# A change to a kernel

A Trainium2 kernel in raw Bass. Each change is traced through the code before it is run; then its result is given, and at the end why.

## The inputs

The reference program's inputs, by name, type and shape:

~~~text
L0_attn_hidden_states: float32 [1, 2048, 128]
L0_attn_Wq: float32 [128, 128]
L0_attn_Wk: float32 [128, 128]
L0_attn_Wv: float32 [128, 128]
L0_attn_Wg: float32 [128, 128]
L0_attn_Wo: float32 [128, 128]
L0_attn_lepe_w: float32 [128, 1, 5]
L0_attn_lepe_b: float32 [128]
L0_ffn_Wqkv: float32 [6, 128, 3072]
L0_ffn_q_scale: float32 [6, 64]
L0_ffn_k_scale: float32 [6, 64]
L0_ffn_Wo: float32 [6, 1024, 128]
L0_ffn_ln_g: float32 [6, 128]
L0_ffn_ln_b: float32 [6, 128]
L0_ffn_W1: float32 [6, 128, 682]
L0_ffn_b1: float32 [6, 682]
L0_ffn_W2: float32 [6, 341, 128]
L0_ffn_b2: float32 [6, 128]
~~~

## The kernel

This version passes the check below. Parts that the changes do not touch are left out, as marked.

~~~python
from contextlib import ExitStack
import concourse.bass as bass
import numpy as np
from concourse import mybir
F32 = mybir.dt.float32
F32R = mybir.dt.float32r
BF16 = mybir.dt.bfloat16
ALU = mybir.AluOpType
ACT = mybir.ActivationFunctionType
AX = mybir.AxisListType
P = 128
S = 2048
D = 128
T = 256
G = S // T
C = T // P
NCH = S // P
T1 = 512
G1 = S // T1
C1 = T1 // P
W = 32
NW = P // W
DEPTH = 6
N = DEPTH * G
H = 16
DH = 64
HALF = DH // 2
HQ = 4
HP = H // 2
INNER = H * DH
F = 341
FT = [(0, 128), (128, 128), (256, 85)]
KEYS = 2 * W
H1, DK = 8, 16
KLEPE = 5
NEG = -1e25
TINY = 1e-24
LN_EPS = 1e-5
QK_SCALE = 8.0
LG, LB, B1A, B1G, B2 = 0, 1, 2, 5, 8
VB, KB, QB = 0, 1, 2
HIGH = ("whv_done", "whk_done", "whq_done")
LOW = ("wlv_done", "wlk_done", "wlq_done")
PTB, WO, NORM, FF = 4, 5, 6, 7
SCHEDULE = """a_vs0 a_v0 a_vs1 b_lnq a_sqy0 a_sqx0 b_rcq a_v1 a_mx0 a_rot0 a_x0 a_my0 b_sub0 b_rq w_h1 b_scale0 a_sqy1
    b_max0 c_xs b_exp0 a_mx1 a_rot1 a_y0 c_xb b_nrm0 c_zsq a_sqx1 a_halo a_xs+1 a_my1 c_rs b_sum0 b_s0 b_scale1
    a_lnk b_rqt b_s1 a_sqy2 a_x1 b_pto0 b_sub1 c_zh a_rh a_y1 c_wo c_zl b_s2 c_mu b_s3 c_var a_norm0 a_x2 b_pto1
    a_rl a_rck a_y2 b_pt0 b_exp1 a_rot2 a_sqx2 b_max1 b_oto0 c_zn a_mx2 a_my2 b_sum1 c_gelu0 b_pt1 b_att0 b_nrm1
    b_att1 c_h0 w_l0 a_sp0 a_rot3 a_kn0 w_h0 a_xh+1 a_sp1 b_wo a_kn1 a_xl+1 a_x3 a_sqy3 b_pto2 a_y3 b_pt2 c_hm0
    c_h1 a_mx3 a_my3 w_l1 b_att2 c_hm1 c_gelu1 b_xb a_sqx3 b_pt3 c_h2 b_pto3 c_hm2 a_norm1 c_gelu2 b_att3 c_wh
    c_wl w_h2 c_fin c_down w_l2 b_oto1""".split()
LAG = {"w": 0, "a": 0, "b": 1, "c": 2}
EARLY = """a_xs0 a_xh0 a_xl0 a_halo0 a_v0 a_vs0 a_v1 a_vs1 a_x0 a_y0 a_mx0 a_my0 a_sqy0 a_sqx0 a_rot0
    a_x1 a_y1 a_mx1 a_my1 a_sqy1 a_sqx1 a_rot1 a_norm0 a_sum0 a_rck0 a_lnk0 a_rh0 a_rl0 a_sp0 a_sp1 a_kn0 a_kn1""".split()
def part(token):
    name, plus = (token[:-2], 1) if token.endswith("+1") else (token, 0)
    return name.rstrip("0123456789"), int(name[-1]) if name[-1].isdigit() else 0, LAG[token[0]] - plus
def run(parts, tail):
    for it in range(-1, N + 2):
        for name, i, lag in map(part, SCHEDULE):
            early = it == lag and name + str(i) in EARLY
            if name in parts and 0 <= it - lag < N and not early:
                parts[name](it - lag, i)
        if it >= N:
            for g in range(G - 2) if it == N else (G - 2, G - 1):
                tail(g)
def constants():
    f32 = np.float32
    t = np.arange(S, dtype=f32)
    half = np.arange(0, DH, 2, dtype=f32)
    inv_freq = (f32(1.0) / f32(10000.0) ** (half / f32(DH))).astype(f32)
    freqs = (t[:, None] * inv_freq[None, :]).astype(f32)
    base = ((half + f32(0.4 * DH)) / f32(1.4 * DH)).astype(f32)
    scale = (base[None, :] ** ((t - S // 2) / (W // 2)).astype(f32)[:, None]).astype(f32)
    cos, sin = np.cos(freqs), np.sin(freqs)
    per_token = [cos * scale, sin * scale, cos / scale, sin / scale]
    rope = np.stack([np.concatenate([a.T] * HQ, 0) for a in per_token], 1).astype(f32)
    rope = np.ascontiguousarray(rope.reshape(P, 4, G, T).transpose(2, 0, 1, 3))
    both = lambda a: np.concatenate([a, a], 1)
    inv1 = (f32(1.0) / f32(10000.0) ** (np.arange(0, DK, 2, dtype=f32) / f32(DK))).astype(f32)
    fr1 = (t[:, None] * inv1[None, :]).astype(f32)
    c1, s1 = both(np.cos(fr1)), both(np.sin(fr1))
    s1[:, :DK // 2] *= -1
    rope1 = np.stack([c1, s1], 1).astype(f32).reshape(NCH, P, 2, DK).transpose(1, 0, 2, 3)
    a = np.arange(P) % W
    kk = np.arange(KEYS)
    seen = (kk[None, :] >= a[:, None]) & (kk[None, :] <= a[:, None] + W)
    first = seen & ~((np.arange(P)[:, None] < W) & (kk[None, :] < W))
    mask = np.where(np.stack([first, seen, np.roll(first, W, 0)], 1), 0.0, NEG)
    ind = np.zeros((P, W), f32)
    sel = np.zeros((P, HQ, P), f32)
    for hq in range(HQ):
        ind[hq * W:(hq + 1) * W, hq] = 1
        for q in range(HQ):
            sel[W * q + hq, q, hq * W:(hq + 1) * W] = 1
# ... lines 96 to 105 left out
def program(nc, a):
    with ExitStack() as ctx:
        def sb(name, shape, dt=F32):
            return ctx.enter_context(nc.sbuf_tensor(name, shape, dt))
        def sem(name):
            return ctx.enter_context(nc.semaphore(name))
        ps = ctx.enter_context(nc.psum_tensor("ps", [P, 8, 512], F32))
        XA = sb("XA", [P, 1 + S])
        XB = sb("XB", [P, 1 + 2 * T])
# ... lines 115 to 122 left out
        vecc = sb("vecc", [P, 2, 9])
        Kt = sb("Kt", [P, 2, HQ, T])
        Kb = sb("Kb", [P, HP, T])
        Kh = sb("Kh", [P, HP, W])
        Qtb = sb("Qtb", [P, 2, 2, HQ, T])
        UV = sb("UV", [P, 2, 4, 2 * T])
        sq = sb("sq", [P, 2, 2, 2 * T])
        xs = sb("xs", [P, T])
        xh = sb("xh", [P, 2, T], F32R)
        xl = sb("xl", [P, 2, T], F32R)
        raw = sb("raw", [P, 3 * INNER])
        w1raw = sb("w1raw", [P, 2 * F])
        Vs = sb("Vs", [P, 2, C, 512])
        V2 = sb("V2", [P, 2, 4 * C, 512])
        E = sb("E", [P, C, HP, 2, KEYS])
        PT = sb("PT", [P, HP, P])
        OT = sb("OT", [P, C, HP, P])
        R = sb("R", [P, 2, T])
        Rh = sb("Rh", [P, T], F32R)
        Rl = sb("Rl", [P, T], F32R)
        rq = sb("rq", [P, C, HQ, HQ])
        mx = sb("mx", [P, C, H])
        rs = sb("rs", [P, C, H])
        ri = sb("ri", [P, C, H])
        zs = sb("zs", [P, T])
        zr = sb("zr", [P, T])
        zh = sb("zh", [P, T], F32R)
        zl = sb("zl", [P, T], F32R)
        hid = sb("hid", [P, 3, T])
        mask = sb("mask", [P, 3, KEYS], BF16)
        identb = sb("identb", [P, P], BF16)
        ident = sb("ident", [P, P])
        ind = sb("ind", [P, W])
        sel = sb("sel", [P, HQ, P], F32R)
        mean = sb("mean", [P, P])
        cen = sb("cen", [P, P])
        ln256 = sb("ln256", [P, 1])
        eps = sb("eps", [P, 1])
        zq = hid[:, 0, :]
        hf = D // 2
        V2flat = V2[:, :, :, :].rearrange("p a w n -> p (a w n)")
        xt = V2flat[:, 0:S].rearrange("p (c n) -> p c n", c=NCH)
        xn = V2flat[:, S:2 * S].rearrange("p (c n) -> p c n", c=NCH)
        wc = V2flat[:, 2 * S:2 * S + KLEPE * D].rearrange("p (i n) -> p i n", i=KLEPE)
        lrow = V2flat[:, 2 * S + KLEPE * D:2 * S + 2 * KLEPE * D].rearrange("p (i n) -> p i n", i=KLEPE)
        xr = raw[:, 0:S].rearrange("p (c n) -> p c n", c=NCH)
        Qt = Qtb[:, 0, :, :, :]
        Qb = Qtb[:, 1, :, :, :].rearrange("p h j t -> p (h j) t")
        Qflat = Qtb[:, :, :, :, :].rearrange("p a h j t -> p (a h j t)")
        qT = Qflat[:, 0:S]
        wb = Qflat[:, S:S + 5 * P]
        kvs = Qflat[:, S + 5 * P:S + 6 * P]
        ksb = Qflat[:, S + 6 * P:S + 7 * P]
        blk = Qflat[:, S + 7 * P:S + 8 * P]
        lw = Qflat[:, S + 8 * P:S + 8 * P + KLEPE + 1]
        ksum = Qflat[:, S + 8 * P + 8:S + 8 * P + 9]
        vsum = Qflat[:, S + 8 * P + 9:S + 8 * P + 10]
        xsum = Qflat[:, S + 8 * P + 10:S + 8 * P + 11]
        seq = Qflat[:, S + 8 * P + 11:S + 8 * P + 12]
        rope1 = rope[:, 1, :, :].rearrange("p i t -> p (i t)")[:, 0:NCH * 2 * DK].rearrange("p (c a n) -> p c a n", c=NCH, a=2)
        stats = E[:, 0, 0:4, :, :].rearrange("p j r n -> p (j r n)")[:, 0:6 * NCH].rearrange("p (c n) -> p c n", c=NCH)
        mv = E[:, 0, 4:8, :, :].rearrange("p j r n -> p (j r n)")[:, 0:2 * NCH].rearrange("p (c n) -> p c n", c=NCH)
        rstd1 = OT[:, 0, 0, 0:NCH]
        Eflat = E[:, :, :, :, :].rearrange("p c j r k -> p (c j r k)")
        den, mix = Eflat[:, 0:T1], Eflat[:, T1:2 * T1]
        o1 = [Eflat[:, (2 + i) * T1:(3 + i) * T1] for i in range(2)]
        sqf = sq[:, :, :, :].rearrange("p a b n -> p (a b) n")
        Kst = Kt[:, :, :, :].rearrange("p h q t -> p (h q) t")
        SEMS = """const_in x_in b1_in scratch_out out_done
            bn_done mv_done rs1_done xn_done xT_done qkv1_done u1_done qk1_done v1_done kv_done kvs_done
            qT_done xsum_done wc_done dn_done nm_done cp_done gt_done dv_done rd_done t1_done t2_done o1_done y1_done x1_done memset_done pool_set sel_done
            tab_in w_in w1_in veca_in wo_in w2_in vecc_in whv_done whk_done whq_done wlv_done wlk_done wlq_done w1h_done w1l_done xa_done xs_done xh_done xl_done
            vproj_done vs_done v2_in v2_halo k_in q_in proj_done sq_done mul_done rot_done norm_done rc_done ln_done r_done
            rh_done rl_done rkb_done khat_done k_halo rqt_done rq_done s_done e_done m_done sub_done p_done rs_done
            ri_done pt_done pts_done pn_done o_done ots_done wo_done xb_done cb_done z_act mu_done
            zsq_done var_done zln_done rstd_done zn_done zb_done zh_done zl_done h_done gelu_done hm_done w2_done
            fin_done fin_sum""".split()
        s = {name: sem(name) for name in SEMS}
        block = ctx.enter_context(nc.Block())
        @block.sync
        def _(e):
            e.dma_start(xt, a["x"].rearrange("(c p) n -> p c n", p=P)).then_inc(s["x_in"], 16)
            for dst, src in ((ident[:, :], a["c_ident"]), (Kst[:, 0:3, P:P + KEYS], a["c_mask"]),
                             (ind[:, :], a["c_ind"]), (Kst[:, 0:HQ, 0:P], a["c_sel"])):
                e.dma_start(dst, src).then_inc(s["const_in"], 16)
            for i, name in enumerate(("Wq", "Wk", "Wv", "Wg", "Wo")):
                e.dma_start(wb[:, i * P:(i + 1) * P], a[name]).then_inc(s["b1_in"], 16)
            e.dma_start(blk, a["c_blk"]).then_inc(s["b1_in"], 16)
            e.dma_start(lw, a["lepe"]).then_inc(s["b1_in"], 16)
            e.dma_start(lrow, a["lrow"]).then_inc(s["b1_in"], 16)
            e.dma_start(rope1, a["c_rope1"]).then_inc(s["b1_in"], 16)
            def weights_a(l):
                if l:
                    for low in LOW:
                        e.wait_ge(s[low], l)
                    e.wait_ge(s["mul_done"], (l - 1) * G * 16)
                e.dma_start(raw[:, :], a["Wqkv"][l]).then_inc(s["w_in"], 16)
                e.dma_start(veca[:, l % 2, :], a["veca"][l]).then_inc(s["veca_in"], 16)
            def weights_b(l):
                if l:
                    e.wait_ge(s["wo_done"], l * G * C)
                e.dma_start(wo[:, :, :], a["Wo2"][l]).then_inc(s["wo_in"], 16)
            def weights_c(l):
                if l:
                    e.wait_ge(s["w1l_done"], l)
                    e.wait_ge(s["xa_done"], l * G)
                e.dma_start(w1raw[:, :], a["W1"][l]).then_inc(s["w1_in"], 16)
                e.dma_start(vecc[:, l % 2, :], a["vecc"][l]).then_inc(s["vecc_in"], 16)
            def weights_d(l):
                if l:
                    e.wait_ge(s["w2_done"], l * G)
                e.dma_start(w2[:, :, :], a["W2"][l]).then_inc(s["w2_in"], 16)
            def tables(m):
                if m:
                    e.wait_ge(s["tab_in"], m * 16)
                if m == 1:
                    e.wait_ge(s["u1_done"], 3 * NCH)
                if m >= 2:
                    e.wait_ge(s["mul_done"], (m - 1) * 16)
                e.dma_start(rope[:, m % 2, :, :], a["c_rope"][m % G]).then_inc(s["tab_in"], 16)
            def windows(m):
                e.wait_ge(s["vs_done"], m * 4 + 4)
                if m:
                    e.wait_ge(s["v2_halo"], m * 32)
                if m >= 2:
                    e.wait_ge(s["o_done"], (m - 1) * C)
                for r in range(2):
                    for w in range(NW):
                        e.dma_start(V2[r * DH + W:(r + 1) * DH, m % 2, C * w:C * w + C, :],
                                    Vs[w * W:(w + 1) * W, r, :, :]).then_inc(s["v2_in"], 16)
                    for w in range(NW - 1):
                        e.dma_start(V2[r * DH:r * DH + W, m % 2, C * w + C:C * w + 2 * C, :],
                                    Vs[w * W:(w + 1) * W, r, :, :]).then_inc(s["v2_in"], 16)
                    e.dma_start(V2[r * DH:r * DH + W, m % 2, 1, :], Vs[P - W:P, r, 0, :]).then_inc(s["v2_in"], 16)
            def halo(m):
                e.wait_ge(s["v2_in"], (m + 1) * 256)
                if m:
                    e.wait_ge(s["o_done"], (m - 1) * C + 1)
                for r in range(2):
                    e.dma_start(V2[r * DH:r * DH + W, 1 - m % 2, 0, :],
                                V2[r * DH + W:(r + 1) * DH, m % 2, 4 * C - 1, :]).then_inc(s["v2_halo"], 16)
            def keys(m):
                e.wait_ge(s["khat_done"], m * 2 + 2)
                e.wait_ge(s["k_halo"], m + 1)
                if m:
                    e.wait_ge(s["s_done"], m * C)
                for hq in range(HQ):
                    for half in range(2):
                        p0, j0 = hq // 2 * DH + half * W, hq % 2 * HQ
                        e.dma_start(Kb[p0:p0 + W, j0:j0 + HQ, :],
                                    Kt[hq * W:(hq + 1) * W, half, :, :]).then_inc(s["k_in"], 16)
            def queries(m):
                e.wait_ge(s["rot_done"], m * 8 + 8)
                if m:
                    e.wait_ge(s["s_done"], m * C)
                for hq in range(HQ):
                    for half in range(2):
                        p0, j0 = hq // 2 * DH + half * W, hq % 2 * HQ
                        e.dma_start(Qb[p0:p0 + W, j0:j0 + HQ, :],
                                    Qt[hq * W:(hq + 1) * W, half, :, :]).then_inc(s["q_in"], 16)
            weights_a(0)
            weights_b(0)
            weights_c(0)
            weights_d(0)
            tables(0)
            tables(1)
            keys(0)
            e.wait_ge(s["x1_done"], G1)
            e.dma_start(a["scratch"].rearrange("(c p) n -> p c n", p=P), xt).then_inc(s["scratch_out"], 16)
            e.wait_ge(s["scratch_out"], 16)
            for m in range(N):
                l, g = m // G, m % G
                if 0 < m < N - 1:
                    tables(m + 1)
                if g == 1 and l:
                    weights_b(l)
                if g == 2 and l:
                    weights_d(l)
                windows(m)
                if m:
                    keys(m)
                queries(m)
                halo(m)
                if g == 0 and l + 1 < DEPTH:
                    weights_a(l + 1)
                if g == 2 and l + 1 < DEPTH:
                    weights_c(l + 1)
            for low in LOW:
                e.wait_ge(s[low], DEPTH)
            e.dma_start(xr, a["scratch"].rearrange("(c p) n -> p c n", p=P)).then_inc(s["scratch_out"], 16)
            out = a["out"].rearrange("(c p) n -> p c n", p=P)
            for g in range(G):
                e.wait_ge(s["fin_sum"], g + 1)
                e.dma_start(out[:, g * C:(g + 1) * C, :], xr[:, g * C:(g + 1) * C, :]).then_inc(s["out_done"], 16)
            e.wait_ge(s["out_done"], 16 * G)
        @block.tensor
        def _(e):
            def mm(out, lhsT, rhs, start=True, stop=True, **kw):
                return e.matmul(out, lhsT, rhs, start=start, stop=stop, **kw)
            def mm3(out, hi, lo, mh, ml, start=True, stop=True):
                mm(out, hi, mh, start, False)
                mm(out, lo, mh, False, False)
                return mm(out, hi, ml, False, stop)
            e.wait_ge(s["const_in"], 64)
            e.wait_ge(s["memset_done"], 5)
            for g in range(G1):
                for c in range(C1):
                    e.wait_ge(s["xn_done"], g * C1 + c + 1)
                    ins = e.transpose(ps[:, g, c * P:(c + 1) * P], xn[:, g * C1 + c, :], ident[:, :])
                ins.then_inc(s["xT_done"], 1)
            e.wait_ge(s["b1_in"], 16 * 9)
            def kv_sums(c):
                e.wait_ge(s["qk1_done"], c + 1)
                e.wait_ge(s["v1_done"], c + 1)
                b = c % 2
                k_t = UV[:, b, 1, P:2 * P]
                mm(ps[:, 2, 0:P + 1], k_t, sqf[:, b, 0:P + 1], c == 0, c == NCH - 1)
                if c >= 4 and c % 2 == 0:
                    e.wait_ge(s["qT_done"], c // 2 - 1)
                e.transpose(ps[:, 4 + (c // 2) % 2, (c % 2) * P:(c % 2 + 1) * P], UV[:, b, 1, 0:P],
                            ident[:, :]).then_inc(s["kv_done"], 1)
            e.wait_ge(s["xa_done"], G)
            for c in range(NCH):
                if c >= 2:
                    e.wait_ge(s["u1_done"], 3 * (c - 1))
# ... lines 348 to 350 left out
                if c >= 1:
                    kv_sums(c - 1)
            kv_sums(NCH - 1)
            e.wait_ge(s["xsum_done"], 1)
            mm(ps[:, 2, P + 1:P + 2], wb[:, 2 * P:3 * P], xsum).then_inc(s["kv_done"], 1)
            e.wait_ge(s["u1_done"], 3 * NCH)
            e.wait_ge(s["v1_done"], NCH)
            def a_v(m, c):
                xs = slice(c * P, (c + 1) * P)
                if c == 0:
                    e.wait_ge(s["xl_done"], m + 1)
                if c == 0 and m % G == 0:
                    e.wait_ge(s["wlv_done"], m // G + 1)
                for r in range(2):
                    if c == 1:
                        e.wait_ge(s["vs_done"], m * 4 + r + 1)
                    elif m and r == 0:
                        e.wait_ge(s["sq_done"], m * 8)
                    elif m:
                        e.wait_ge(s["mul_done"], m * 16)
                    cols = slice(VB * INNER + r * 512, VB * INNER + (r + 1) * 512)
                    mm3(ps[:, r, :], xh[:, m % 2, xs], xl[:, m % 2, xs], wh[:, cols], wl[:, cols]).then_inc(s["vproj_done"], 1)
            def project(m, p, half):
                for i in range(2):
                    c0 = (KB if p < 2 else QB) * INNER + half * 512 + (2 * (p % 2) + i) * P
                    ins = mm3(ps[:, half, i * T:(i + 1) * T], wh[:, c0:c0 + P], wl[:, c0:c0 + P], xh[:, m % 2, :],
                              xl[:, m % 2, :])
                ins.then_inc(s["proj_done"], 1)
            def a_x(m, p):
                if p % 2 == 0 and m % G == 0:
                    e.wait_ge(s[LOW[KB + p // 2]], m // G + 1)
                if p == 0:
                    e.wait_ge(s["vs_done"], m * 4 + 3)
                elif p == (3 if m else 2):
                    e.wait_ge(s["khat_done"], m * 2 + 1)
                else:
                    e.wait_ge(s["sq_done"], m * 8 + 2 * p)
                project(m, p, 0)
            def a_y(m, p):
                if p == 0:
                    e.wait_ge(s["vs_done"], m * 4 + 4)
                elif p == (3 if m else 2):
                    e.wait_ge(s["khat_done"], m * 2 + 2)
                else:
                    e.wait_ge(s["mul_done"], m * 16 + 4 * p)
                project(m, p, 1)
# ... lines 397 to 408 left out
            def a_sp(m, b):
                e.wait_ge(s["rl_done"], m + 1)
                if b == 0:
                    e.wait_ge(s["sq_done"], m * 8 + (6 if m else 4))
                else:
                    e.wait_ge(s["mul_done"], m * 16 + (12 if m else 8))
                for i in range(2):
                    out = ps[:, b, i * T:(i + 1) * T]
                    mm(out, sel[:, 2 * b + i, :], Rh[:, :], True, False)
                    ins = mm(out, sel[:, 2 * b + i, :], Rl[:, :], False, True)
                ins.then_inc(s["rkb_done"], 1)
            def b_rqt(n, _):
                e.wait_ge(s["r_done"], n * 2 + 2)
                for c in range(C):
                    ins = e.transpose(ps[:, NORM, T + c * P:T + (c + 1) * P], R[:, 1, c * P:(c + 1) * P], ident[:, :])
                ins.then_inc(s["rqt_done"], 1)
            def b_s(n, i):
                c, heads = i // 2, range(i % 2 * HQ, i % 2 * HQ + HQ)
                if n == 0 and i == 0:
                    e.wait_ge(s["x1_done"], G1)
                chosen = 0 if n % G == 0 and c == 0 else 1
                if i % 2 == 0:
# ... lines 431 to 497 left out
            def b_wo(n, _):
                out_proj(n, 0)
            def c_wo(j, _):
                out_proj(j, 1)
            def c_mu(j, _):
                e.wait_ge(s["z_act"], j * 2 + 2)
                mm(ps[:, WO, 0:T], cen[:, :], zs[:, :]).then_inc(s["mu_done"], 1)
            def c_var(j, _):
                e.wait_ge(s["zsq_done"], j + 1)
                mm(ps[:, WO, T:2 * T], mean[:, :], zq[:, :]).then_inc(s["var_done"], 1)
# ... lines 508 to 520 left out
            def c_down(j, _):
                e.wait_ge(s["hm_done"], j * 3 + 3)
                if j % G == 0:
                    e.wait_ge(s["w2_in"], j // G * 16 + 16)
                for i, (_, width) in enumerate(FT):
                    ins = mm(ps[:, FF, 0:T], w2[0:width, i, :], hid[0:width, i, :], i == 0, i == 2)
                ins.then_inc(s["w2_done"], 1)
# ... lines 528 to 530 left out
                    e.wait_ge(s["fin_sum"], g - 1)
                else:
                    e.wait_ge(s["sq_done"], N * 8)
                    e.wait_ge(s["mul_done"], N * 16)
                for c in range(C):
                    ins = e.transpose(ps[:, g % 2, c * P:(c + 1) * P], XA[:, 1 + g * T + c * P:1 + g * T + (c + 1) * P],
                                      ident[:, :])
                ins.then_inc(s["fin_done"], 1)
            def tokens_of(g):
                return slice(1 + g * T1, 1 + (g + 1) * T1)
            def m_sums(g):
                e.wait_ge(s["kvs_done"], 4)
                e.wait_ge(s["qT_done"], NCH // 2)
                if g:
                    e.wait_ge(s["dv_done"], g)
                mm(ps[:, 2, :], ksb, qT[:, g * T1:(g + 1) * T1]).then_inc(s["dn_done"], 1)
                if g:
                    e.wait_ge(s["t1_done"], g)
                mm(ps[:, 5, :], kvs, qT[:, g * T1:(g + 1) * T1]).then_inc(s["nm_done"], 1)
            def m_conv(g):
                e.wait_ge(s["wc_done"], 1)
                if g:
                    e.wait_ge(s["t2_done"], g)
                for k, i in enumerate((2, 0, 1, 3, 4)):
                    lo, hi = max(0, 2 - i - g * T1), min(T1, S + 2 - i - g * T1)
                    x0 = 1 + g * T1 + i - 2
                    ins = mm(ps[:, 3, lo:hi], wc[:, i, :], XA[:, x0 + lo:x0 + hi], k == 0, k == KLEPE - 1,
                             skip_group_check=True)
                ins.then_inc(s["cp_done"], 1)
            def m_gate(g):
                if g:
                    e.wait_ge(s["o1_done"], g)
                mm(ps[:, 4, :], wb[:, 3 * P:4 * P], XA[:, tokens_of(g)]).then_inc(s["gt_done"], 1)
            def m_out(g):
                e.wait_ge(s["o1_done"], g + 1)
                if g:
                    e.wait_ge(s["x1_done"], g)
                for c in range(C1):
                    ins = mm(ps[:, 7, c * P:(c + 1) * P], o1[g % 2][:, c * P:(c + 1) * P], wb[:, 4 * P:5 * P])
                ins.then_inc(s["y1_done"], 1)
            a_v(0, 0)
            m_conv(0)
            m_sums(0)
            a_v(0, 1)
            m_gate(0)
            m_sums(1)
            a_x(0, 0)
            a_y(0, 0)
            m_out(0)
            m_conv(1)
            m_gate(1)
            m_sums(2)
            a_x(0, 1)
            a_y(0, 1)
            m_out(1)
            m_conv(2)
            m_gate(2)
            m_sums(3)
            a_norm(0, 0)
            m_out(2)
            m_conv(3)
            e.wait_ge(s["sel_done"], 4)
            a_sp(0, 0)
            a_sp(0, 1)
            m_gate(3)
            m_out(3)
            run({"a_v": a_v, "a_x": a_x, "a_y": a_y, "a_norm": a_norm, "a_sp": a_sp, "b_rqt": b_rqt, "b_s": b_s, "b_pt": b_pt,
                 "b_att": b_att, "b_wo": b_wo, "c_wo": c_wo, "c_mu": c_mu, "c_var": c_var, "c_h": c_h,
                 "c_down": c_down}, tail)
        @block.vector
        def _(e):
            e.memset(mean[:, :], 1.0 / D).then_inc(s["memset_done"], 1)
            e.memset(XA[:, 0:1], 0.0).then_inc(s["memset_done"], 1)
            e.memset(XB[:, 0:1], 0.0).then_inc(s["memset_done"], 1)
            e.memset(sqf[:, 0:2, P:P + 1], 1.0).then_inc(s["memset_done"], 1)
            e.memset(seq, float(S)).then_inc(s["memset_done"], 1)
            e.wait_ge(s["x_in"], 16)
            for c in range(NCH):
                e.bn_stats(stats[:, c, :], xt[:, c, :]).then_inc(s["bn_done"], 1)
            for c in range(NCH):
                e.wait_ge(s["bn_done"], c + 1)
                e.bn_aggr(mv[:, c, :], stats[:, c, :]).then_inc(s["mv_done"], 1)
            e.wait_ge(s["mv_done"], NCH)
            e.tensor_scalar(rstd1, mv[:, :, 1], LN_EPS, None, ALU.add).then_inc(s["mv_done"], 1)
            e.wait_ge(s["rs1_done"], 2)
            for c in range(NCH):
                e.tensor_scalar(xn[:, c, :], xt[:, c, :], mv[:, c, 0:1], rstd1[:, c:c + 1], ALU.subtract,
                                ALU.mult).then_inc(s["xn_done"], 1)
            e.wait_ge(s["const_in"], 64)
            e.tensor_copy(sel[:, :, :], Kst[:, 0:HQ, 0:P]).then_inc(s["sel_done"], 1)
            e.tensor_copy(mask[:, :, :], Kst[:, 0:3, P:P + KEYS]).then_inc(s["sel_done"], 1)
            e.tensor_copy(identb[:, :], ident[:, :]).then_inc(s["sel_done"], 1)
            e.tensor_scalar(cen[:, :], ident[:, :], -1.0 / D, None, ALU.add).then_inc(s["sel_done"], 1)
            for g in range(G1):
                e.wait_ge(s["xT_done"], g + 1)
                e.tensor_copy(XA[:, 1 + g * T1:1 + (g + 1) * T1], ps[:, g, :]).then_inc(s["xa_done"], 2)
            e.wait_ge(s["b1_in"], 16 * 9)
            hd = DK // 2
            for c in range(NCH):
                e.wait_ge(s["qkv1_done"], c + 1)
                if c >= 2:
                    e.wait_ge(s["qk1_done"], c - 1)
                src = ps[:, c % 2, 0:2 * P].rearrange("p (h d) -> p h d", d=DK)
                u = UV[:, c % 2, 0, 0:2 * P].rearrange("p (h d) -> p h d", d=DK)
                v = UV[:, c % 2, 0, 2 * P:4 * P].rearrange("p (h d) -> p h d", d=DK)
                tab = lambda i, d0, d1: rope1[:, c, i:i + 1, d0:d1].broadcast_to([P, 2 * H1, d1 - d0])
                e.tensor_tensor(u, src, tab(0, 0, DK), ALU.mult).then_inc(s["u1_done"], 1)
# ... lines 638 to 642 left out
                e.tensor_tensor(UV[:, c % 2, 1, 0:2 * P], UV[:, c % 2, 0, 0:2 * P], UV[:, c % 2, 0, 2 * P:4 * P],
                                ALU.add).then_inc(s["qk1_done"], 1)
            e.wait_ge(s["kv_done"], NCH + 1)
            e.tensor_scalar(ksum, ps[:, 2, P:P + 1], float(DK) ** -0.5, None, ALU.mult).then_inc(s["kvs_done"], 1)
            e.tensor_copy(vsum, ps[:, 2, P + 1:P + 2]).then_inc(s["kvs_done"], 1)
# ... lines 648 to 650 left out
            def m_ratio(g):
                e.wait_ge(s["dv_done"], g + 1)
                e.reciprocal(den, den).then_inc(s["rd_done"], 1)
                e.wait_ge(s["nm_done"], g + 1)
                e.wait_ge(s["rd_done"], g + 1)
                e.scalar_tensor_tensor(mix, ps[:, 5, :], vsum, den, ALU.add, ALU.mult).then_inc(s["t1_done"], 1)
            def m_mix(g):
                e.wait_ge(s["cp_done"], g + 1)
                e.wait_ge(s["t1_done"], g + 1)
                e.scalar_tensor_tensor(mix, ps[:, 3, :], lw[:, KLEPE:KLEPE + 1], mix, ALU.add, ALU.add).then_inc(s["t2_done"], 1)
                e.wait_ge(s["gt_done"], g + 1)
                e.wait_ge(s["t2_done"], g + 1)
                if g >= 2:
                    e.wait_ge(s["y1_done"], g - 1)
                e.tensor_tensor(o1[g % 2], ps[:, 4, :], mix, ALU.mult).then_inc(s["o1_done"], 1)
            def m_add(g):
                e.wait_ge(s["y1_done"], g + 1)
                xg = xt[:, g * C1:(g + 1) * C1, :]
                e.tensor_tensor(xg, ps[:, 7, :].rearrange("p (c n) -> p c n", c=C1), xg, ALU.add).then_inc(s["x1_done"], 1)
            def multiply(m, p, half):
                side, l = p // 2, m // G
                for i in range(2):
                    slot, table = ((0, 0), (1, 1), (2, 1), (3, 0))[2 * half + i]
                    t0 = (2 if side == 0 else 0) + table
                    e.scalar_tensor_tensor(UV[:, p % 2, slot, :].rearrange("p (i t) -> p i t", i=2),
# ... lines 676 to 678 left out
                                           ALU.mult).then_inc(s["mul_done"], 1)
            def a_mx(m, p):
                if p == 0:
                    e.wait_ge(s["tab_in"], m * 16 + 16)
                if p == 0 and m % G == 0:
                    e.wait_ge(s["veca_in"], m // G * 16 + 16)
                if m or p >= 2:
                    e.wait_ge(s["rot_done"], m * 8 + 2 * p - 2)
                e.wait_ge(s["proj_done"], m * 8 + 2 * p + 1)
                multiply(m, p, 0)
            def a_my(m, p):
                e.wait_ge(s["sq_done"], m * 8 + 2 * p + 1)
                multiply(m, p, 1)
            def clamp(step, side):
                e.wait_ge(s["norm_done"], step * 2 + side + 1)
                if step and side == 0:
                    e.wait_ge(s["rl_done"], step)
                elif step:
                    e.wait_ge(s["rqt_done"], step)
                e.tensor_scalar(R[:, side, :], ps[:, NORM, side * T:(side + 1) * T], TINY, None,
                                ALU.max).then_inc(s["rc_done"], 1)
            def a_rck(m, _):
                clamp(m, 0)
            def b_rcq(n, _):
                clamp(n, 1)
            def a_kn(m, b):
                e.wait_ge(s["rkb_done"], m * 2 + b + 1)
                e.wait_ge(s["rot_done"], m * 8 + 2 * b + 2)
                k = Kt[:, :, 2 * b:2 * b + 2, :]
                r = ps[:, b:b + 1, :].rearrange("p o (i t) -> p o i t", i=2)
                e.tensor_tensor(k, r.broadcast_to([P, 2, 2, T]), k, ALU.mult).then_inc(s["khat_done"], 1)
            def b_rq(n, _):
                e.wait_ge(s["rqt_done"], n + 1)
                rqt = ps[:, NORM, T:T + C * P].rearrange("p (c q r) -> p c r q", c=C, q=HQ)
                e.tensor_scalar(rq[:, :, :, :], rqt[:, :, 0:HQ, :], QK_SCALE, None, ALU.mult).then_inc(s["rq_done"], 1)
            def heads(x):
                return x.rearrange("p j r k -> p (j r) k")
# ... lines 716 to 724 left out
            def b_max(n, c):
                e.wait_ge(s["e_done"], n * C + c + 1)
                e.tensor_reduce(mx[:, c], heads(E[:, c]), AX.X, ALU.max).then_inc(s["m_done"], 1)
            def b_sum(n, c):
                e.wait_ge(s["p_done"], n * C + c + 1)
                e.tensor_reduce(rs[:, c], heads(E[:, c]), AX.X, ALU.add).then_inc(s["rs_done"], 1)
                e.wait_ge(s["rs_done"], n * C + c + 1)
                e.reciprocal(ri[:, c], rs[:, c]).then_inc(s["ri_done"], 1)
# ... lines 733 to 742 left out
            def b_xb(n, _):
                residual(n, 0)
            def c_xb(j, _):
                residual(j, 1)
            def c_zn(j, _):
                e.wait_ge(s["rstd_done"], j + 1)
                if j % G == 0:
                    e.wait_ge(s["vecc_in"], j // G * 16 + 16)
                e.scalar_tensor_tensor(zs[:, :], ps[:, WO, 0:T], vecc[:, j // G % 2, LG:LG + 1], zr[:, :], ALU.mult,
                                       ALU.mult).then_inc(s["zn_done"], 1)
            def c_hm(j, i):
                width = FT[i][1]
                e.wait_ge(s["gelu_done"], j * 3 + i + 1)
                e.scalar_tensor_tensor(hid[0:width, i, :], ps[0:width, FF, T:2 * T],
                                       vecc[0:width, j // G % 2, B1A + i:B1A + i + 1], hid[0:width, i, :], ALU.add,
                                       ALU.mult).then_inc(s["hm_done"], 1)
            def c_fin(j, _):
                e.wait_ge(s["w2_done"], j + 1)
                e.wait_ge(s["xs_done"], min(j + 2, N) * 2)
                x0 = 1 + j % 2 * T
                e.scalar_tensor_tensor(XA[:, j % G * T + 1:j % G * T + T + 1], ps[:, FF, 0:T],
                                       vecc[:, j // G % 2, B2:B2 + 1], XB[:, x0:x0 + T], ALU.add,
                                       ALU.add).then_inc(s["xa_done"], 1)
            def tail(g):
                e.wait_ge(s["scratch_out"], 32)
                e.wait_ge(s["fin_done"], g + 1)
                xg = xr[:, g * C:(g + 1) * C, :]
                e.tensor_tensor(xg, ps[:, g % 2, 0:T].rearrange("p (c n) -> p c n", c=C), xg, ALU.add).then_inc(s["fin_sum"], 1)
            m_ratio(0)
            m_mix(0)
            m_ratio(1)
            a_mx(0, 0)
            a_my(0, 0)
            m_add(0)
            m_mix(1)
            m_ratio(2)
            a_mx(0, 1)
            a_my(0, 1)
            m_add(1)
            m_mix(2)
            m_ratio(3)
            a_rck(0, 0)
            m_add(2)
            a_kn(0, 0)
            a_kn(0, 1)
            m_mix(3)
            m_add(3)
            run({"a_mx": a_mx, "a_my": a_my, "a_rck": a_rck, "b_rcq": b_rcq, "a_kn": a_kn, "b_rq": b_rq, "b_scale": b_scale,
                 "b_max": b_max, "b_sum": b_sum, "b_xb": b_xb, "c_xb": c_xb, "c_zn": c_zn,
                 "c_hm": c_hm, "c_fin": c_fin}, tail)
        @block.scalar
        def _(e):
            def act(out, in_, f=ACT.Copy, **kw):
                return e.activation(out, in_, f, **kw)
            def logarithm_and_exponential():
                e.preload_act_table_set("natural_log_exp_and_others")
            logarithm_and_exponential()
            e.wait_ge(s["mv_done"], NCH + 1)
            act(rstd1, rstd1, ACT.Ln).then_inc(s["rs1_done"], 1)
            e.wait_ge(s["rs1_done"], 1)
            act(rstd1, rstd1, ACT.Exp, scale=-0.5).then_inc(s["rs1_done"], 1)
            e.wait_ge(s["memset_done"], 5)
            e.wait_ge(s["pool_set"], 2)
            def high_parts(i):
                o = slice(i * INNER, (i + 1) * INNER)
                act(wh[:, o], raw[:, o]).then_inc(s[HIGH[i]], 1)
            e.wait_ge(s["w_in"], 16)
            for i in range(3):
                high_parts(i)
            e.wait_ge(s["xa_done"], G)
            act(Eflat[:, 0:S], XA[:, 1:1 + S], accum_out=xsum).then_inc(s["xsum_done"], 1)
            def q_transposed(pr):
                e.wait_ge(s["kv_done"], 2 * pr + 2)
                act(qT[:, pr * 2 * P:(pr + 1) * 2 * P], ps[:, 4 + pr % 2, 0:2 * P]).then_inc(s["qT_done"], 1)
            for c in range(NCH):
                e.wait_ge(s["qkv1_done"], c + 1)
                if c >= 2:
                    e.wait_ge(s["kv_done"], c - 1)
                act(sqf[:, c % 2, 0:P], ps[:, 6 + c % 2, 0:P]).then_inc(s["v1_done"], 1)
                if c >= 3 and c % 2 == 1:
                    q_transposed(c // 2 - 1)
            q_transposed(NCH // 2 - 1)
            e.wait_ge(s["w1_in"], 16)
            act(w1h[:, :], w1raw[:, :]).then_inc(s["w1h_done"], 1)
            def w_h(k, i):
                l = k // G + 1
                if k % G == G - 1 and l < DEPTH:
                    e.wait_ge(s["w_in"], l * 16 + 16)
# ... lines 831 to 835 left out
            def c_wh(j, _):
                l = j // G + 1
                if j % G == G - 1 and l < DEPTH:
                    e.wait_ge(s["w1_in"], l * 16 + 16)
                    e.wait_ge(s["h_done"], j * 3 + 3)
                    act(w1h[:, :], w1raw[:, :]).then_inc(s["w1h_done"], 1)
            def a_xs(m, _):
                x0 = m % G * T
                e.wait_ge(s["xa_done"], m + 1)
                if m:
                    e.wait_ge(s["xl_done"], m)
                act(xs[0:hf, :], XA[0:hf, x0 + 1:x0 + 1 + T]).then_inc(s["xs_done"], 1)
                act(xs[hf:, :], XA[hf:, x0:x0 + T]).then_inc(s["xs_done"], 1)
            def a_xh(m, _):
                e.wait_ge(s["xs_done"], m * 2 + 2)
                if m >= 2:
                    e.wait_ge(s["proj_done"], (m - 1) * 8)
                act(xh[:, m % 2, :], xs[:, :]).then_inc(s["xh_done"], 1)
            def a_halo(m, _):
                if m % G:
                    e.wait_ge(s["k_in"], m * 128)
                    e.wait_ge(s["s_done"], (m - 1) * C + 1)
                    act(Kh[:, :, :], Kb[:, :, T - W:]).then_inc(s["k_halo"], 1)
            def a_vs(m, c):
                if c == 0 and m:
                    e.wait_ge(s["v2_in"], m * 256)
                for r in range(2):
                    e.wait_ge(s["vproj_done"], m * 4 + 2 * c + r + 1)
                    act(Vs[:, r, c, :], ps[:, r, :]).then_inc(s["vs_done"], 1)
            def a_sqy(m, p):
                e.wait_ge(s["proj_done"], m * 8 + 2 * p + 2)
                if m or p >= 2:
                    e.wait_ge(s["norm_done"], m * 2 + p // 2)
                act(sq[:, p % 2, 1, :], ps[:, 1, :], ACT.Square).then_inc(s["sq_done"], 1)
            def a_sqx(m, p):
                e.wait_ge(s["mul_done"], m * 16 + 4 * p + 2)
                act(sq[:, p % 2, 0, :], ps[:, 0, :], ACT.Square).then_inc(s["sq_done"], 1)
            def inverse_root(step, side):
                e.wait_ge(s["rc_done"], step * 2 + side + 1)
                act(R[:, side, :], R[:, side, :], ACT.Ln, scale=2.0 ** 16).then_inc(s["ln_done"], 1)
                e.wait_ge(s["ln_done"], step * 2 + side + 1)
                act(R[:, side, :], R[:, side, :], ACT.Exp, scale=-0.5, bias=ln256[:, 0:1]).then_inc(s["r_done"], 1)
            def a_lnk(m, _):
                inverse_root(m, 0)
            def b_lnq(n, _):
                inverse_root(n, 1)
            def a_rh(m, _):
                e.wait_ge(s["r_done"], m * 2 + 1)
                if m:
                    e.wait_ge(s["rkb_done"], m * 2)
                act(Rh[:, :], R[:, 0, :]).then_inc(s["rh_done"], 1)
            def b_exp(n, c):
                e.wait_ge(s["sub_done"], n * C + c + 1)
                act(E[:, c], E[:, c], ACT.Exp).then_inc(s["p_done"], 1)
            def b_pto(n, i):
                e.wait_ge(s["pt_done"], n * 4 + i + 1)
                if i % 2 == 0 and (i or n):
                    e.wait_ge(s["o_done"], n * C + i // 2)
                act(PT[:, i % 2 * HQ:i % 2 * HQ + HQ, :], ps[:, PTB, :]).then_inc(s["pts_done"], 1)
            def b_oto(n, c):
                for i in range(2):
                    if i == 0:
                        e.wait_ge(s["o_done"], n * C + c + 1)
                    if i == 0 and n:
                        e.wait_ge(s["wo_done"], (n - 1) * C + c + 1)
                    act(OT[:, c, 4 * i:4 * i + 4, :], ps[:, 2 + i, :]).then_inc(s["ots_done"], 1)
# ... lines 902 to 907 left out
                act(zs[0:hf, :], XB[0:hf, x0 + 1:x0 + 1 + T]).then_inc(s["z_act"], 1)
                act(zs[hf:, :], XB[hf:, x0:x0 + T]).then_inc(s["z_act"], 1)
            def c_zsq(j, _):
                e.wait_ge(s["mu_done"], j + 1)
                act(zq[:, :], ps[:, WO, 0:T], ACT.Square).then_inc(s["zsq_done"], 1)
            def c_rs(j, _):
                e.wait_ge(s["var_done"], j + 1)
                act(zr[:, :], ps[:, WO, T:2 * T], ACT.Ln, bias=eps[:, 0:1]).then_inc(s["zln_done"], 1)
                e.wait_ge(s["zln_done"], j + 1)
                act(zr[:, :], zr[:, :], ACT.Exp, scale=-0.5).then_inc(s["rstd_done"], 1)
            def c_zh(j, _):
                e.wait_ge(s["zn_done"], j + 1)
                act(zs[:, :], zs[:, :], ACT.Identity, bias=vecc[:, j // G % 2, LB:LB + 1]).then_inc(s["zb_done"], 1)
                e.wait_ge(s["zb_done"], j + 1)
                act(zh[:, :], zs[:, :]).then_inc(s["zh_done"], 1)
            def c_gelu(j, i):
                width = FT[i][1]
                e.wait_ge(s["h_done"], j * 3 + i + 1)
                act(hid[0:width, i, :], ps[0:width, FF, 0:T], ACT.Gelu,
                    bias=vecc[0:width, j // G % 2, B1G + i:B1G + i + 1]).then_inc(s["gelu_done"], 1)
                if i == 2:
                    logarithm_and_exponential()
            def m_den(g):
                e.wait_ge(s["dn_done"], g + 1)
                if g:
                    e.wait_ge(s["t1_done"], g)
                act(den, ps[:, 2, :], ACT.Identity, bias=seq).then_inc(s["dv_done"], 1)
            a_xs(0, 0)
            a_xh(0, 0)
            a_vs(0, 0)
            m_den(0)
            a_vs(0, 1)
            m_den(1)
            a_sqy(0, 0)
            a_sqx(0, 0)
            m_den(2)
            a_sqy(0, 1)
            a_sqx(0, 1)
            m_den(3)
            a_lnk(0, 0)
            a_rh(0, 0)
            run({"w_h": w_h, "c_wh": c_wh, "a_xs": a_xs, "a_xh": a_xh, "a_halo": a_halo, "a_vs": a_vs, "a_sqy": a_sqy, "a_sqx": a_sqx,
                 "a_lnk": a_lnk, "b_lnq": b_lnq, "a_rh": a_rh, "b_exp": b_exp, "b_pto": b_pto, "b_oto": b_oto, "c_xs": c_xs,
                 "c_zsq": c_zsq, "c_rs": c_rs, "c_zh": c_zh, "c_gelu": c_gelu}, lambda g: None)
        @block.gpsimd
        def _(e):
            e.memset(ln256[:, :], float(np.log(256.0))).then_inc(s["pool_set"], 1)
            e.memset(eps[:, :], LN_EPS).then_inc(s["pool_set"], 1)
            def low_parts(i):
                o = slice(i * INNER, (i + 1) * INNER)
                e.tensor_tensor(wl[:, o], raw[:, o], wh[:, o], ALU.subtract).then_inc(s[LOW[i]], 1)
            for i in range(3):
                e.wait_ge(s[HIGH[i]], 1)
                low_parts(i)
            e.wait_ge(s["b1_in"], 16 * 9)
            e.tensor_tensor(wc, lrow, wb[:, 2 * P:3 * P].unsqueeze(1).broadcast_to([P, KLEPE, D]), ALU.mult).then_inc(s["wc_done"], 1)
            e.wait_ge(s["w1h_done"], 1)
            e.tensor_tensor(w1l[:, :], w1raw[:, :], w1h[:, :], ALU.subtract).then_inc(s["w1l_done"], 1)
            def w_l(k, i):
                l = k // G + 1
                if k % G == G - 1 and l < DEPTH:
                    e.wait_ge(s[HIGH[i]], l + 1)
                    low_parts(i)
            def c_wl(j, _):
                l = j // G + 1
                if j % G == G - 1 and l < DEPTH:
                    e.wait_ge(s["w1h_done"], l + 1)
                    e.tensor_tensor(w1l[:, :], w1raw[:, :], w1h[:, :], ALU.subtract).then_inc(s["w1l_done"], 1)
            def a_xl(m, _):
                e.wait_ge(s["xh_done"], m + 1)
                e.tensor_tensor(xl[:, m % 2, :], xs[:, :], xh[:, m % 2, :], ALU.subtract).then_inc(s["xl_done"], 1)
            def a_halo(m, _):
                if m % G == 0:
                    if m:
                        e.wait_ge(s["s_done"], (m - 1) * C + 1)
                    e.memset(Kh[:, :, :], 0.0).then_inc(s["k_halo"], 1)
            def a_rot(m, p):
                if p == 0:
                    e.wait_ge(s["sel_done"], 4)
                if m == 0 and p == 2:
                    e.wait_ge(s["x1_done"], G1)
                if m and p % 2 == 0:
                    e.wait_ge(s["k_in" if p == 0 else "q_in"], m * 128)
                q = 2 * (p % 2)
                for half, (x, y, op, count) in enumerate(((0, 2, ALU.subtract, 3), (3, 1, ALU.add, 4))):
                    e.wait_ge(s["mul_done"], m * 16 + 4 * p + count)
                    dst = (Kt if p < 2 else Qt)[:, half, q:q + 2, :]
                    u, v = (UV[:, p % 2, i, :].rearrange("p (i t) -> p i t", i=2) for i in (x, y))
                    e.tensor_tensor(dst, u, v, op).then_inc(s["rot_done"], 1)
            def a_rl(m, _):
                e.wait_ge(s["rh_done"], m + 1)
                e.tensor_tensor(Rl[:, :], R[:, 0, :], Rh[:, :], ALU.subtract).then_inc(s["rl_done"], 1)
            def b_sub(n, c):
                e.wait_ge(s["m_done"], n * C + c + 1)
                ev = E[:, c].rearrange("p j r k -> p (j r) k")
                e.tensor_tensor(ev, ev, mx[:, c].unsqueeze(2).broadcast_to([P, H, KEYS]), ALU.subtract).then_inc(s["sub_done"], 1)
            def c_zl(j, _):
                e.wait_ge(s["zh_done"], j + 1)
                e.tensor_tensor(zl[:, :], zs[:, :], zh[:, :], ALU.subtract).then_inc(s["zl_done"], 1)
            def b_nrm(n, c):
                e.wait_ge(s["ri_done"], n * C + c + 1)
                ev = E[:, c].rearrange("p j r k -> p (j r) k")
                e.tensor_tensor(ev, ev, ri[:, c].unsqueeze(2).broadcast_to([P, H, KEYS]), ALU.mult).then_inc(s["pn_done"], 1)
            a_xl(0, 0)
            a_halo(0, 0)
            a_rot(0, 0)
            a_rot(0, 1)
            a_rl(0, 0)
            run({"b_nrm": b_nrm, "w_l": w_l, "c_wl": c_wl, "c_zl": c_zl, "a_xl": a_xl, "a_halo": a_halo, "a_rot": a_rot, "a_rl": a_rl, "b_sub": b_sub},
                lambda g: None)
def kernel(**inputs):
    import numpy as _np
    import concourse.bacc as _bacc
    from concourse import mybir as _mybir
    from concourse.bass_utils import run_bass_kernel_spmd as _run
    inp = {k: _np.ascontiguousarray(v) for k, v in inputs.items()}
    A = lambda k: inp["L0_attn_" + k]
    B = lambda k: inp["L0_ffn_" + k]
    arrays = {"x": A("hidden_states").reshape(S, D)}
    for k in ("Wq", "Wk", "Wv", "Wg", "Wo"):
        arrays[k] = A(k).T
    arrays["lrow"] = _np.broadcast_to(A("lepe_w").reshape(D, KLEPE).T.reshape(1, KLEPE, D), (P, KLEPE, D))
    arrays["lepe"] = _np.concatenate([A("lepe_w").reshape(D, KLEPE), A("lepe_b").reshape(D, 1)], 1)
    wqkv = B("Wqkv").reshape(DEPTH, D, 3, INNER)
    by_half = lambda x: x.reshape(DEPTH, D, HQ, HQ, 2, HALF).transpose(0, 1, 4, 2, 3, 5).reshape(DEPTH, D, INNER)
    by_pair = lambda x: x.reshape(DEPTH, D, HQ, 2, 2, DH).transpose(0, 1, 3, 4, 2, 5).reshape(DEPTH, D, INNER)
    arrays["Wqkv"] = _np.concatenate([by_pair(wqkv[:, :, 2]), by_half(wqkv[:, :, 1]), by_half(wqkv[:, :, 0])], 2)
    arrays["W1"] = B("W1")
    arrays["Wo2"] = B("Wo").reshape(DEPTH, 2, 2, 2, 2, DH, D).transpose(0, 2, 5, 3, 4, 1, 6).reshape(DEPTH, P, HP, D)
    w2 = _np.zeros((DEPTH, 3 * P, D), _np.float32)
    w2[:, :F] = B("W2")
    arrays["W2"] = w2.reshape(DEPTH, 3, P, D).transpose(0, 2, 1, 3)
    halves = lambda x: _np.tile(x.reshape(DEPTH, 1, 2, HALF), (1, HQ, 1, 1)).transpose(0, 1, 3, 2).reshape(DEPTH, P, 2)
    arrays["veca"] = _np.concatenate([halves(B("k_scale")), halves(B("q_scale"))], 2)
    vecc = _np.zeros((DEPTH, P, 9), _np.float32)
    vecc[:, :, LG], vecc[:, :, LB], vecc[:, :, B2] = B("ln_g"), B("ln_b"), B("b2")
    for i, (f0, m) in enumerate(FT):
        vecc[:, :m, B1A + i] = B("b1")[:, f0:f0 + m]
        vecc[:, :m, B1G + i] = B("b1")[:, F + f0:F + f0 + m]
    arrays["vecc"] = vecc
    arrays.update(constants())
    arrays = {k: _np.ascontiguousarray(v) for k, v in arrays.items()}
    nc = _bacc.Bacc("TRN2", target_bir_lowering=False, num_devices=1)
    aps = {k: nc.dram_tensor("in_" + k, v.shape, _mybir.dt.from_np(v.dtype), kind="ExternalInput").ap()
           for k, v in arrays.items()}
    aps["out"] = nc.dram_tensor("out_0", (S, D), _mybir.dt.float32, kind="ExternalOutput").ap()
    aps["scratch"] = nc.dram_tensor("scratch", (S, D), _mybir.dt.float32, kind="Internal").ap()
    program(nc, aps)
    r = _run(nc, [{"in_" + k: v for k, v in arrays.items()}], core_ids=[0])
    return r.results[0]["out_0"].reshape(1, S, D)
~~~

## The check

Each version is built for the chip and then run in the instruction-level simulator with its race detector on. The run must end, and the outputs must be finite and agree with the reference within bounds. A version can fail by a data race, a semaphore race, a deadlock, NaN or inf, wrong values, a read of memory that it has not written, or a refusal by the build. The simulator fills memory that was never written with NaN and refuses most reads of bytes that still belong to an earlier tile.

## Change 1, to the kernel above

~~~diff
--- before.py
+++ after.py
@@ -51,7 +51,8 @@
     c_wl w_h2 c_fin c_down w_l2 b_oto1""".split()
 LAG = {"w": 0, "a": 0, "b": 1, "c": 2}
 EARLY = """a_xs0 a_xh0 a_xl0 a_halo0 a_v0 a_vs0 a_v1 a_vs1 a_x0 a_y0 a_mx0 a_my0 a_sqy0 a_sqx0 a_rot0
-    a_x1 a_y1 a_mx1 a_my1 a_sqy1 a_sqx1 a_rot1 a_norm0 a_sum0 a_rck0 a_lnk0 a_rh0 a_rl0 a_sp0 a_sp1 a_kn0 a_kn1""".split()
+    a_x1 a_y1 a_mx1 a_my1 a_sqy1 a_sqx1 a_rot1 a_norm0 a_sum0 a_rck0 a_lnk0 a_rh0 a_rl0 a_sp0 a_sp1 a_kn0 a_kn1
+    a_x2 a_y2 a_mx2 a_my2 a_sqy2 a_sqx2 a_rot2""".split()
 def part(token):
     name, plus = (token[:-2], 1) if token.endswith("+1") else (token, 0)
     return name.rstrip("0123456789"), int(name[-1]) if name[-1].isdigit() else 0, LAG[token[0]] - plus
@@ -161,10 +162,11 @@
         zq = hid[:, 0, :]
         hf = D // 2
         V2flat = V2[:, :, :, :].rearrange("p a w n -> p (a w n)")
-        xt = V2flat[:, 0:S].rearrange("p (c n) -> p c n", c=NCH)
-        xn = V2flat[:, S:2 * S].rearrange("p (c n) -> p c n", c=NCH)
-        wc = V2flat[:, 2 * S:2 * S + KLEPE * D].rearrange("p (i n) -> p i n", i=KLEPE)
-        lrow = V2flat[:, 2 * S + KLEPE * D:2 * S + 2 * KLEPE * D].rearrange("p (i n) -> p i n", i=KLEPE)
+        xt = V2flat[:, 3 * S:4 * S].rearrange("p (c n) -> p c n", c=NCH)
+        xn = V2flat[:, 0:S].rearrange("p (c n) -> p c n", c=NCH)
+        w0 = 2 * S + 512
+        wc = V2flat[:, w0:w0 + KLEPE * D].rearrange("p (i n) -> p i n", i=KLEPE)
+        lrow = V2flat[:, w0 + KLEPE * D:w0 + 2 * KLEPE * D].rearrange("p (i n) -> p i n", i=KLEPE)
         xr = raw[:, 0:S].rearrange("p (c n) -> p c n", c=NCH)
         Qt = Qtb[:, 0, :, :, :]
         Qb = Qtb[:, 1, :, :, :].rearrange("p h j t -> p (h j) t")
@@ -286,10 +288,10 @@
             weights_d(0)
             tables(0)
             tables(1)
+            windows(0)
             keys(0)
             e.wait_ge(s["x1_done"], G1)
             e.dma_start(a["scratch"].rearrange("(c p) n -> p c n", p=P), xt).then_inc(s["scratch_out"], 16)
-            e.wait_ge(s["scratch_out"], 16)
             for m in range(N):
                 l, g = m // G, m % G
                 if 0 < m < N - 1:
@@ -298,8 +300,10 @@
                     weights_b(l)
                 if g == 2 and l:
                     weights_d(l)
-                windows(m)
+                if m == 1:
+                    e.wait_ge(s["scratch_out"], 16)
                 if m:
+                    windows(m)
                     keys(m)
                 queries(m)
                 halo(m)
@@ -569,8 +573,8 @@
                     ins = mm(ps[:, 7, c * P:(c + 1) * P], o1[g % 2][:, c * P:(c + 1) * P], wb[:, 4 * P:5 * P])
                 ins.then_inc(s["y1_done"], 1)
             a_v(0, 0)
+            m_sums(0)
             m_conv(0)
-            m_sums(0)
             a_v(0, 1)
             m_gate(0)
             m_sums(1)
@@ -593,6 +597,8 @@
             a_sp(0, 0)
             a_sp(0, 1)
             m_gate(3)
+            a_x(0, 2)
+            a_y(0, 2)
             m_out(3)
             run({"a_v": a_v, "a_x": a_x, "a_y": a_y, "a_norm": a_norm, "a_sp": a_sp, "b_rqt": b_rqt, "b_s": b_s, "b_pt": b_pt,
                  "b_att": b_att, "b_wo": b_wo, "c_wo": c_wo, "c_mu": c_mu, "c_var": c_var, "c_h": c_h,
@@ -786,6 +792,8 @@
             a_kn(0, 0)
             a_kn(0, 1)
             m_mix(3)
+            a_mx(0, 2)
+            a_my(0, 2)
             m_add(3)
             run({"a_mx": a_mx, "a_my": a_my, "a_rck": a_rck, "b_rcq": b_rcq, "a_kn": a_kn, "b_rq": b_rq, "b_scale": b_scale,
                  "b_max": b_max, "b_sum": b_sum, "b_xb": b_xb, "c_xb": c_xb, "c_zn": c_zn,
@@ -946,6 +954,8 @@
             m_den(3)
             a_lnk(0, 0)
             a_rh(0, 0)
+            a_sqy(0, 2)
+            a_sqx(0, 2)
             run({"w_h": w_h, "c_wh": c_wh, "a_xs": a_xs, "a_xh": a_xh, "a_halo": a_halo, "a_vs": a_vs, "a_sqy": a_sqy, "a_sqx": a_sqx,
                  "a_lnk": a_lnk, "b_lnq": b_lnq, "a_rh": a_rh, "b_exp": b_exp, "b_pto": b_pto, "b_oto": b_oto, "c_xs": c_xs,
                  "c_zsq": c_zsq, "c_rs": c_rs, "c_zh": c_zh, "c_gelu": c_gelu}, lambda g: None)
@@ -985,7 +995,7 @@
                 if p == 0:
                     e.wait_ge(s["sel_done"], 4)
                 if m == 0 and p == 2:
-                    e.wait_ge(s["x1_done"], G1)
+                    e.wait_ge(s["nm_done"], G1)
                 if m and p % 2 == 0:
                     e.wait_ge(s["k_in" if p == 0 else "q_in"], m * 128)
                 q = 2 * (p % 2)
@@ -1013,6 +1023,7 @@
             a_rot(0, 0)
             a_rot(0, 1)
             a_rl(0, 0)
+            a_rot(0, 2)
             run({"b_nrm": b_nrm, "w_l": w_l, "c_wl": c_wl, "c_zl": c_zl, "a_xl": a_xl, "a_halo": a_halo, "a_rot": a_rot, "a_rl": a_rl, "b_sub": b_sub},
                 lambda g: None)
 def kernel(**inputs):
~~~

### Trace

1. The hunks, in order.
   - `EARLY` gains the p=2 parts of step 0: `a_x2 a_y2 a_mx2 a_my2 a_sqy2 a_sqx2 a_rot2`.
   - The views on `V2flat` move: `xt` to 3S:4S, `xn` to 0:S, and `wc`/`lrow` to start at `w0 = 2 * S + 512`.
   - On the sync queue, `windows(0)` goes before `keys(0)`. The `scratch_out` wait moves to m == 1, and the loop calls `windows(m)` only for m > 0.
   - PE: `m_sums(0)` comes before `m_conv(0)` (banks 2, 5, 3).
   - PE: `a_x(0, 2)`, `a_y(0, 2)` before `m_out(3)` (banks 0, 1).
   - DVE: `a_mx(0, 2)`, `a_my(0, 2)` before `m_add(3)`.
   - ACT: `a_sqy(0, 2)`, `a_sqx(0, 2)` after `a_rh(0, 0)`.
   - GpSimd: `a_rot` at m == 0, p == 2 waits `nm_done` 4 instead of `x1_done` 4, and `a_rot(0, 2)` follows `a_rl(0, 0)`.

2. `EARLY`. `early = it == lag and name + str(i) in EARLY` with lag 0 skips exactly the step-0 instance of each. Seven names are added, and seven calls appear: PE two, DVE two, ACT two, GpSimd one. None is lost or run twice.

3. V2 layout. C=2, so V2 holds 2 × 8 × 512 = 8192 elements per partition, which is 4S. Slot 0 is 0..4095 and slot 1 is 4096..8191. `xn` takes 0..2047. `wc` takes 4608..5247, `lrow` 5248..5887, `xt` 6144..8191. Nothing overlaps, and 4096..4607 (slot 1, index 0) is empty.

4. Does `windows(0)`, now early, overwrite live `xn`? It waits `vs_done` 4. ACT issues `a_vs` only after its own `wait_ge(s["xa_done"], G)`. DVE reaches `xa_done` 8 after `xT_done` 4, and those increments sit on the transposes that read `xn`. The DVE writes precede them through `xn_done`. The chain closes. `xt`, `wc` and `lrow` lie in slot 1, which this call does not touch.

5. Are all of slot 0's bytes written before attention uses them? For each r the first group writes rows W.. of indices 0..7. The second writes the lower rows of indices 2..7, and the last DMA does index 1. Index 0's lower rows get nothing at m=0. They lie in 0..511, which `xn` filled with finite numbers; before the change `xt` did so. `first` masks those keys in the first window with `NEG`, so finite stale values are harmless if `b_scale`, left out, applies the mask selected by `chosen`, as it must for the base. 2048..4095 starts unwritten but is indices 4..7, fully covered.

6. `halo(0)` writes slot 1, index 0, lower rows: 4096..4607. Its source is slot 0, index 7, after `v2_in` 256. The count is (4+3+1)·2 = 16 DMAs of 16, which is 256. The destination is the gap left by `+ 512`, so neither `wc` nor `xt` is hit, even while the scratch DMA runs.

7. `windows(1)` covers all of slot 1 except those rows, so it overwrites `xt`, `wc` and `lrow`. The scratch store reads `xt`; `if m == 1: e.wait_ge(s["scratch_out"], 16)` stands before `windows(m)`. That full 16 means the transfer ended, as the Trainium skill's DMA page says of completion counts. `m_add(3)` is covered by `x1_done` 4 earlier on the same queue. The last reader of `wc`, `m_conv(3)`, precedes `m_out(3)` on PE, whose `y1_done` 4 `m_add(3)` awaits. `lrow` was read before `wc_done`. Closed. The second scratch DMA still follows the first one's wait, so `scratch_out` 32 stays unambiguous.

8. Can the sync queue block? `windows(0)` needs `vs_done` 4, from PE `a_v(0, 0/1)` and ACT `a_vs`. These need weights and `xl_done`, with all loads issued earlier on the queue. `keys(0)` then needs `khat_done` 2, `k_halo` 1; neither depends on `v2_in`, and the x1 chain has no need of the keys. No cycle.

9. PE swap. `m_sums(0)` waits `kvs_done` 4 and `qT_done` 8, then writes banks 2 and 5. The old contents were read by then: `kvs_done` follows the DVE reads of bank 2, and `qT_done` 8 the ACT reads of banks 4 and 5. The left-out lines that finish `kvs_done` come before `m_ratio(0)` on DVE, in code that ran before `m_conv` had any consumer. `m_conv(0)` writes bank 3, whose transpose was copied out before `xa_done` 8.

10. PE `a_x(0, 2)`: `wlq_done` 1, then `p == (3 if m else 2)` gives `khat_done` 1. Bank 0 last held `a_sp(0, 0)`'s output, read by `a_kn(0, 0)`, which gives that count. `a_y(0, 2)` waits `khat_done` 2 for bank 1. `proj_done` goes 5, 6, in p order. Gate and output use banks 4 and 7.

11. DVE and ACT on p=2. `a_mx` waits `rot_done` 2 (UV slot 0 free after `a_rot(0, 0)`) and `proj_done` 5; it reads bank 0 and brings `mul_done` to 10. `a_sqy` waits `proj_done` 6 and `norm_done` 1, reads bank 1, and gives `sq_done` 5. `a_my` waits `sq_done` 5 before reading bank 1, so `mul_done` reaches 12. `a_sqx` waits `mul_done` 10 before reading bank 0, giving `sq_done` 6. The two engines never share a bank at once. `sq[:, 0]` is free after `a_norm(0, 0)`; `a_sqx` sits behind that same ACT wait.

12. Could the prologue deadlock? DVE `m_mix(3)` needs `cp_done` 4 and `gt_done` 4, both on PE before `a_x(0, 2)`. PE `a_x/a_y(0, 2)` need `a_kn(0, 0/1)`, on DVE before `m_mix(3)`. `a_kn` needs `a_sp`, which needs GpSimd `a_rl`, which needs ACT `a_rh`, issued before `a_sqy(0, 2)`. Then `a_mx`, `a_sqy`, `a_my` follow without needing `m_out(3)`. `m_out(3)` has `o1_done` 4 from `m_mix(3)` and `x1_done` 3 from `m_add(2)`. Acyclic.

13. GpSimd `a_rot(0, 2)` writes `Qt`, halves at flat 0..511 and 1024..1535, aliasing `qT`. The printed readers of `qT` are the two matmuls in `m_sums`. `nm_done` is on the second, and PE matmuls complete in program order, so 4 covers both of all four groups. `wb`, `lw`, `vsum` lie at S and above, in `Qb`; `queries(0)` writes that after the sync queue's `x1_done` wait, which remains. The operands wait `mul_done` 11 and 12, supplied by `a_my(0, 2)`.

14. Did GpSimd lean on the dropped `x1_done` for later work? `b_sub` and `b_nrm` touch E, aliasing `den` and `o1`, but wait `m_done` and `ri_done`, behind PE's `b_s` at n == 0, which still waits `x1_done`. `a_rot(0, 3)` writes `Qt` too, behind the same `nm_done`. Counts stay consistent: `a_x(0, 3)` waits `sq_done` 6, `a_y(0, 3)` `mul_done` 12.

15. No fault was found. The riskiest new access is `windows(0)` and then `windows(1)` writing over the aliased phase-one data; the `vs_done` chain closes the first, and the moved `scratch_out` wait with `x1_done` closes the second. The earlier `Qt` write is closed by `nm_done` 4. The left-out bodies of `a_norm`, `b_att` and `b_scale` remain unseen. The forecast is a pass.

Verdict before the run: it passes the check (chance of passing: 93 in 100).

### Result

The version passed the check. It also gave the right result on a Trainium2 chip.

## Why change 1 passed

A near version read memory that it had not written, or went out of bounds:

~~~text
RuntimeError: Attempt to read data for sbuf tensor V2 (id: 29) accessed memory that's partially uninitialized
~~~

From that version to this one:

~~~diff
--- before.py
+++ after.py
@@ -164,5 +164,5 @@
         V2flat = V2[:, :, :, :].rearrange("p a w n -> p (a w n)")
         xt = V2flat[:, 3 * S:4 * S].rearrange("p (c n) -> p c n", c=NCH)
-        xn = V2flat[:, S:2 * S].rearrange("p (c n) -> p c n", c=NCH)
+        xn = V2flat[:, 0:S].rearrange("p (c n) -> p c n", c=NCH)
         w0 = 2 * S + 512
         wc = V2flat[:, w0:w0 + KLEPE * D].rearrange("p (i n) -> p i n", i=KLEPE)
~~~

`windows(0)` leaves a gap. Its groups write `V2[r * DH + W:(r + 1) * DH, 0, 0:8, :]`, then the lower 32 rows of each half for indices 2..7, then for index 1. The lower rows of index 0, flat columns 0..511 of `V2flat`, get no write at step 0. The halo cannot help: `halo(0)` fills slot 1, since its target is `1 - m % 2`.

The line that keeps this right is `xn = V2flat[:, 0:S]`. `xn` is written on all 128 partitions over 0..2047 before the transposes, so the gap holds finite leftovers. In the kernel before change 1, `xt` at `0:S` did this.

The near version differs only there. With `xn` at `S:2 * S`, columns 2048..4095, and `xt` at 6144..8191, nothing writes the gap. An access covering index 0 then meets written upper rows and unwritten lower rows, which fits "V2 ... partially uninitialized". The reader is likely the attention matmul of step 0 in `b_att`, left out; the message does not name it.

The deciding rule comes from the check and the message: most reads of never-written memory are refused, as the one of `V2` was. That the mask then removes the finite leftovers rests on `first` and on left-out lines that apply the mask, and agrees with the passing result.

The trace in hindsight. The forecast was right. Step 5 decided it: it found that index 0's lower rows get no DMA at m=0 and that `xn` at 0..2047 supplies finite bytes there; the near version's message confirms that gap. Step 15 ranks the overwrites by `windows(0)` and `windows(1)` as riskiest, yet the near run failed on the gap of step 5.

One detail of step 5 is unsupported: it gives the mask selected by `chosen` to `b_scale`, a DVE part, but the printed `chosen` is a local of `b_s` on PE, whose remaining lines are left out. 

Step 5 rested on left-out lines applying `first`, and step 9 on left-out lines that finish `kvs_done`; the pass settles both for the simulator, and the correct chip result agrees.

To carry over. When scratch views that alias a buffer are moved, list the parts of the buffer that its real writers skip on the first step and check that some earlier view still fills them with finite data. Here that is `V2` slot 0, index 0, lower rows.
